# A change to a kernel

A Trainium2 kernel in raw Bass. Each change is traced through the code before it is run; then its result is given, and at the end why.

## The inputs

The reference program's inputs, by name, type and shape:

~~~text
L0_attn_x: float32 [2, 1024, 256]
L0_attn_Wq: float32 [256, 256]
L0_attn_Wk: float32 [256, 256]
L0_attn_Wv: float32 [256, 256]
L0_attn_Wo: float32 [256, 256]
L0_ffn_router_w: float32 [256, 16]
L0_ffn_W1: float32 [16, 256, 512]
L0_ffn_W2: float32 [16, 512, 256]
L1_attn_Wq_down: float32 [256, 48]
L1_attn_q_norm_w: float32 [48]
L1_attn_Wq_up: float32 [48, 2048]
L1_attn_Wq_rope: float32 [256, 1024]
L1_attn_Wkv_down: float32 [256, 64]
L1_attn_kv_norm_w: float32 [64]
L1_attn_Wk_up: float32 [64, 2048]
L1_attn_Wv_up: float32 [64, 2048]
L1_attn_Wk_rope: float32 [256, 1024]
L1_attn_Wout: float32 [2048, 256]
L1_ffn_base_w: float32 [256, 256]
L1_ffn_base_b: float32 [256]
L1_ffn_router_w: float32 [8, 256]
L1_ffn_router_b: float32 [8]
L1_ffn_lora_A: float32 [8, 256, 16]
L1_ffn_lora_B: float32 [8, 16, 256]
~~~

## The kernel

This version passes the check below. Parts that the changes do not touch are left out, as marked.

~~~python
from contextlib import ExitStack
import numpy as np
import concourse.bass as bass
from concourse import mybir
F32 = mybir.dt.float32
F32R = mybir.dt.float32r
I32 = mybir.dt.int32
U32 = mybir.dt.uint32
ALU = mybir.AluOpType
ACT = mybir.ActivationFunctionType
AX_X = mybir.AxisListType.X
AX_XY = mybir.AxisListType.XY
P = 128
BATCH, SEQ, D = 2, 1024, 256
NT = BATCH * SEQ // P
TB = SEQ // P
KD = D // P
LN_EPS = 1e-5
NE, FF, TOP = 16, 512, 2
# ... lines 20 to 27 stand in the diff
NG0 = H0 // HG
VW = 32
H1, RD, HD1, DQL, DKVL = 16, 64, 128, 48, 64
NP1 = H1 // 2
NLAT = DQL + DKVL
LEAST = -3.0e38
MLA_SCALE = float(HD1 + RD) ** -0.5
# ... lines 35 to 41 stand in the diff
C_FLOOR = C_EPS + 2
C_CNT = C_FLOOR + 1
C_END = C_CNT + TB
class Sem:
    def __init__(self, handle, each, rep, pool_dma):
        self.handle, self.base = handle, each * rep + (0 if pool_dma else 1)
    def at(self, n):
        return self.base + n
def bcast(ap, axis, n):
    ap = ap.unsqueeze(axis)
    shape = list(ap.shape)
    shape[axis] = n
    return ap.to_broadcast(shape)
class Core:
# ... lines 56 to 59 left out
    def sb(self, ctx, name, shape, dt=F32):
        return ctx.enter_context(self.nc.sbuf_tensor(name, shape, dt))
    def sem(self, name, each=0, rep=0, pool_dma=False):
        if name not in self.handles:
            self.handles[name] = self.ctx.enter_context(self.nc.semaphore(name))
            if not pool_dma:
                self.fresh.append(self.handles[name])
        return Sem(self.handles[name], each, rep, pool_dma)
    def credit(self, sp):
        for handle in self.fresh:
# ... lines 70 to 73 left out
def norm_stats_dve(dve, g, s_mv):
    for t in range(NT):
        dve.bn_aggr(g.MV[:, t, :], g.ST[:, t, :]).then_inc(s_mv.handle, 1)
def norm_sd_act(act, g, s_mv, s_sd):
    act.wait_ge(s_mv.handle, s_mv.at(NT))
    act.activation(g.SD[:, :], g.MV[:, :, 1], ACT.Sqrt, bias=g.C[:, C_EPS:C_EPS + 1]).then_inc(s_sd.handle, NB4)
def norm_rs_dve(dve, g, s_sd, s_rs):
    dve.wait_ge(s_sd.handle, s_sd.at(NB4))
    dve.reciprocal(g.RS[:, :], g.SD[:, :]).then_inc(s_rs.handle, NB4)
    dve.wait_ge(s_rs.handle, s_rs.at(NB4))
def part_sd_act(act, g, s_mv, s_sd, n):
    tiles = slice(n * NT // NB4, (n + 1) * NT // NB4)
    act.wait_ge(s_mv.handle, s_mv.at((n + 1) * NT // NB4))
    act.activation(g.SD[:, tiles], g.MV[:, tiles, 1], ACT.Sqrt, bias=g.C[:, C_EPS:C_EPS + 1]).then_inc(s_sd.handle, 1)
def part_rs_dve(dve, g, s_sd, s_rs, n):
    tiles = slice(n * NT // NB4, (n + 1) * NT // NB4)
    dve.wait_ge(s_sd.handle, s_sd.at(n + 1))
    dve.reciprocal(g.RS[:, tiles], g.SD[:, tiles]).then_inc(s_rs.handle, 1)
# ... lines 92 to 113 stand in the diff
    def __init__(self, g, rep):
        S = lambda name, each, **kind: g.sem("moe_" + name, each, rep, **kind)
        self.g = g
        self.s_yd = S("expert_out_stored", 16 * NTILE, pool_dma=True)
        self.s_in = [S(f"sums_loaded{n}", 32) for n in range(self.NG)]
        self.s_first, self.s_second, self.s_stats = S("first_added", NT), S("second_added", NT), S("row_stats", NT)
        self.rep = rep
# ... lines 121 to 123 left out
    def load(self, sp, groups):
        rows = lambda k: self.g.YG[k * NT * P:(k + 1) * NT * P, :].rearrange("(p t) d -> p t d", t=NT)
        sp.wait_ge(self.s_yd.handle, self.s_yd.at(16 * NTILE))
        for n in groups:
            tiles = slice(n * self.PER, (n + 1) * self.PER)
            ring = slice(n % 2 * self.PER, (n % 2 + 1) * self.PER)
            if n >= 2:
                sp.wait_ge(self.s_second.handle, self.s_second.at((n - 1) * self.PER))
            sp.dma_start(self.Y1[:, tiles, :], rows(0)[:, tiles, :]).then_inc(self.s_in[n].handle, 16)
            sp.dma_start(self.Y2[:, ring, :], rows(1)[:, tiles, :]).then_inc(self.s_in[n].handle, 16)
    def add(self, dve, q, s_mv):
        g = self.g
        tiles = range(2 * q, 2 * q + 2)
        dve.wait_ge(self.s_in[q // 2].handle, self.s_in[q // 2].at(32))
        for t in tiles:
            dve.scalar_tensor_tensor(g.X[:, t, :], self.Y1[:, t, :], g.GH[:, 0, t:t + 1], g.X[:, t, :], ALU.mult, ALU.add).then_inc(self.s_first.handle, 1)
        for t in tiles:
            dve.wait_ge(self.s_first.handle, self.s_first.at(t + 1))
            dve.scalar_tensor_tensor(g.X[:, t, :], self.Y2[:, t % (NT // 2), :], g.GH[:, 1, t:t + 1], g.X[:, t, :], ALU.mult, ALU.add).then_inc(self.s_second.handle, 1)
        for t in tiles:
            dve.wait_ge(self.s_second.handle, self.s_second.at(t + 1))
            dve.bn_stats(g.ST[:, t, :], g.X[:, t, :]).then_inc(self.s_stats.handle, 1)
# ... lines 146 to 155 stand in the diff
    s_max, s_idx = S("top_values", NT), S("top_experts", NT)
# ... lines 157 to 180 stand in the diff
        I8 = sb("I8", [P, NT, 8], U32)
        IF = sb("IF", [P, NT, 8])
        OH = sb("OH", [P, 2, NT, NE])
# ... lines 184 to 244 stand in the diff
                def then_wait(ins):
                    n[0] += 1
                    ins.then_inc(s_dve.handle, 1)
                    dve.wait_ge(s_dve.handle, s_dve.at(n[0]))
                norm_stats_dve(dve, g, s_mv)
                norm_rs_dve(dve, g, s_sd, s_rs)
# ... lines 251 to 258 stand in the diff
                        dve.max(M8[:, t, :], LG[:, t, :]).then_inc(s_max.handle, 1)
                    for t in range(BT * b, BT * (b + 1)):
                        dve.wait_ge(s_max.handle, s_max.at(t + 1))
# ... lines 262 to 270 stand in the diff
                    if b == 0:
                        dve.tensor_reduce(MS[:, 1, :], by_expert, AX_X, ALU.add).then_inc(s_sum.handle, 1)
                    else:
# ... lines 274 to 303 stand in the diff
                pad = NE // 2
                then_wait(dve.tensor_copy(TP[:, 0, pad:], TE[:, :]))
                src, dist = 0, 1
# ... lines 307 to 326 stand in the diff
                then_wait(dve.tensor_scalar(GA[:, :], GR[:, :], 0.5, None, ALU.mult))
                then_wait(dve.tensor_tensor(GB[:, :], GA[:, :], GE[:, :], ALU.mult))
                then_wait(dve.tensor_tensor(LO[:, :], IF[:, :, 0], IF[:, :, 1], ALU.is_lt))
                then_wait(dve.tensor_scalar(HI[:, :], LO[:, :], -1.0, 1.0, ALU.mult, ALU.add))
                then_wait(dve.tensor_tensor(PT[:, 0, :, 0], GA[:, :], LO[:, :], ALU.mult))
                then_wait(dve.tensor_tensor(PT[:, 0, :, 1], GB[:, :], HI[:, :], ALU.mult))
                then_wait(dve.tensor_tensor(PT[:, 1, :, 0], GA[:, :], HI[:, :], ALU.mult))
# ... lines 334 to 349 stand in the diff
                        dve.wait_ge(s_y.handle, s_y.at(2 * i))
                        dve.tensor_copy(HT[:, u], bank(4 + u)[:, :].rearrange("p (k s) -> p k s", s=P)).then_inc(s_thc.handle, 1)
                    for u in range(2):
# ... lines 353 to 360 stand in the diff
                for t in range(NT):
                    act.wait_ge(s_xtp.handle, s_xtp.at(t + 1))
                    if t >= BT:
                        act.wait_ge(s_lgp.handle, s_lgp.at(t - BT + 1))
                    act.copy(XT[:, t % BT], bank(t % 2)[:, 0:KD * P].rearrange("p (k s) -> p k s", s=P)).then_inc(s_xtc.handle, 1)
                    if t % BT == BT - 1:
# ... lines 367 to 374 stand in the diff
                with act.Fori(0, NTILE // 2) as i:
                    for u in range(2):
                        act.wait_ge(s_h.handle, s_h.at(2 * i + u + 1))
                        act.wait_ge(s_thp.handle, s_thp.at(2 * i))
                        act.activation(HS[:, u, :], bank(2 + u)[:, :], ACT.Silu).then_inc(s_hs.handle, 1)
                    for u in range(2):
                        act.wait_ge(s_y.handle, s_y.at(2 * i + u + 1))
                        act.wait_ge(s_yf.handle, s_yf.at(i))
                        act.copy(YS[:, u, :], bank(6 + u)[:, 0:D]).then_inc(s_yc.handle, 1)
            @block.tensor
# ... lines 385 to 391 stand in the diff
                    if t % BT == 0 and b >= 2:
                        pe.wait_ge(s_lgc.handle, s_lgc.at(b - 1))
                    for k in range(KD):
                        ins = pe.matmul(bank(2 + b % 2)[:, t % BT * NE:(t % BT + 1) * NE], XT[:, t % BT, k, :], RW[:, k, :], start=(k == 0), stop=(k == KD - 1))
                    ins.then_inc(s_lgp.handle, 1)
                def batch(b):
                    for t in range(BT * b, BT * (b + 1)):
                        pe.wait_ge(s_xn.handle, s_xn.at(t + 1))
# ... lines 400 to 407 left out
                def ranks(b):
                    pe.wait_ge(s_msk.handle, s_msk.at(b + 1))
                    if b:
                        pe.wait_ge(s_sum.handle, s_sum.at(b))
                    if b >= 2:
                        pe.wait_ge(s_pos.handle, s_pos.at(b - 1))
                    out = bank(4 + b % 2)[:, 0:BT * NE].rearrange("p (t e) -> p t e", e=NE)
                    pe.matmul(out, tri, MK[:, BT * b:BT * (b + 1), :], start=True, stop=False)
                    if b:
                        pe.matmul(out, one, bcast(MS[:, b, :], 1, BT), start=False, stop=False)
                    for a in range(BT - 1):
                        ins = pe.matmul(out[:, a + 1:BT, :], one, bcast(MK[:, BT * b + a, :], 1, BT - 1 - a), start=False, stop=(a == BT - 2))
                    ins.then_inc(s_cnt.handle, 1)
# ... lines 421 to 431 stand in the diff
                def slots_t(u, j, loads):
                    pe.wait_ge(s_xs[u].handle, s_xs[u].at(16 * loads))
                    for k in range(KD):
                        ins = pe.transpose(bank(u)[:, k * P:(k + 1) * P], XS[:, u, k * P:(k + 1) * P], ident)
                    ins.then_inc(s_tap.handle, 1)
                slots_t(0, 0, 1)
                slots_t(1, 1, 1)
                with pe.Fori(0, NTILE // 2) as i:
# ... lines 440 to 454 left out
                    for u in range(2):
                        pe.wait_ge(s_thc.handle, s_thc.at(2 * i + u + 1))
                        pe.wait_ge(s_yc.handle, s_yc.at(2 * i))
                        for k in range(KF):
                            ins = pe.matmul(bank(6 + u)[:, 0:D], HT[:, u, k, :], W2[:, experts[u], k, :], start=(k == 0), stop=(k == KF - 1))
# ... lines 460 to 483 stand in the diff
    s_mv, s_sd, s_rs = norm_sems(g, 1)
    s_xn, s_xtp, s_xtc, s_vp, s_vc = S("xn_tile"), S("xnT_in_psum"), S("xnT_copied"), S("values_in_psum"), S("values_copied")
    s_suf, s_lp, s_lc = S("later_tiles"), S("later_in_psum"), S("later_copied")
# ... lines 487 to 492 left out
    HB = SEQ // 2
# ... lines 494 to 538 left out
    with ExitStack() as ctx:
        sb = lambda name, shape, dt=F32: g.sb(ctx, "att_" + name, shape, dt)
        WQK, WV, WO = sb("Wqk", [P, KD, NG0, P]), sb("Wv", [P, KD, D]), sb("Wo", [P, KD, D])
        XNS, XT = sb("XNS", [P, 2, D]), sb("XT", [P, KD, BATCH * SEQ])
        VV, VS, LV = sb("VV", [P, NT, H0 * VW]), sb("VS", [P, TB - 2, D]), sb("LV", [P, TB, D])
        QT, KT = sb("QT", [P, 2, HG, SEQ], F32R), sb("KT", [P, 2, 2, SEQ], F32R)
        SH, SL = sb("SH", [P, SEQ]), sb("SL", [P, SEQ])
        PT, OT = sb("PT", [P, 2, HG, HB]), sb("OT", [P, HB])
# ... lines 547 to 553 left out
        bank, banks = g.bank, g.banks
        ident = g.C[:, C_ID:C_ID + P]
        one = g.C[:, C_ONE:C_ONE + P]
# ... lines 557 to 570 left out
        with nc.Block() as block:
# ... lines 572 to 592 left out
            def _(pool):
# ... lines 594 to 626 left out
                def out_rows(G, q):
# ... lines 628 to 828 left out
            def _(act):
# ... lines 830 to 884 left out
                ones = lambda n: bcast(one, 1, n)
# ... lines 886 to 926 left out
            def _(dve):
# ... lines 928 to 941 left out
                def low(G, half, src):
# ... lines 943 to 1033 left out
def lora_stage(nc, g, dram, rep, ahead=None):
    S = lambda name, each: g.sem("lora_" + name, each, rep)
    s_w = S("weights", 64)
    s_mv, s_sd, s_rs = norm_sems(g, 3 + 2 * rep)
    s_xn, s_xtp, s_xtc = S("xn_tile", NT), S("xnT_in_psum", NT), S("xnT_copied", NT)
# ... lines 1039 to 1042 left out
    NR = 4
    HT = NT // 2
    with ExitStack() as ctx:
        sb = lambda name, shape, dt=F32: g.sb(ctx, f"lora{rep}_{name}", shape, dt)
        WB, WL, BL, BI = sb("Wbase", [P, KD, D]), sb("Wlora", [P, KD, NL]), sb("B", [P, D]), sb("biases", [P, D + LE])
        XN, XT, HB = sb("XN", [P, NR, D]), sb("XT", [P, NT, KD, P]), sb("HB", [P, D])
        ML, LG = sb("ML", [P, NT, NL]), sb("LG", [P, NT, LE])
        MX, SH, EX, SM, RC, PB = sb("MX", [P, NT]), sb("SH", [P, NT, LE]), sb("EX", [P, NT, LE]), sb("SM", [P, NT]), sb("RC", [P, NT]), sb("PB", [P, NT, LE])
        M8, I8, IF = sb("M8", [P, NT, 8]), sb("I8", [P, NT, 8], U32), sb("IF", [P, NT, 8])
        OH, G1, G2, TS, TR, GT = sb("OH", [P, 2, NT, LE]), sb("G1", [P, NT, LE]), sb("G2", [P, NT, LE]), sb("TS", [P, NT]), sb("TR", [P, NT]), sb("GT", [P, NT, LE])
        GM, MT = sb("GM", [P, NR, LE * LR]), sb("MT", [P, NR, P])
        sums = g.sums.buffers(ctx) if ahead else None
        bank = g.bank
        ident = g.C[:, C_ID:C_ID + P]
        with nc.Block() as block:
# ... lines 1058 to 1196 left out
            def _(dve):
# ... lines 1198 to 1217 left out
                def then_wait(ins):
                    n[0] += 1
                    ins.then_inc(s_step.handle, 1)
                    dve.wait_ge(s_step.handle, s_step.at(n[0]))
                def routed(h):
                    ts = slice(h * HT, (h + 1) * HT)
                    dve.wait_ge(s_mid.handle, s_mid.at((h + 1) * HT))
                    then_wait(dve.tensor_tensor(LG[:, ts, :], ML[:, ts, LE * LR:NL], bcast(BI[:, D:D + LE], 1, HT), ALU.add))
                    then_wait(dve.tensor_reduce(MX[:, ts], LG[:, ts, :], AX_X, ALU.max))
                    then_wait(dve.tensor_tensor(SH[:, ts, :], LG[:, ts, :], bcast(MX[:, ts], 2, LE), ALU.subtract))
                    dve.wait_ge(s_e.handle, s_e.at(h + 1))
                    then_wait(dve.tensor_reduce(SM[:, ts], EX[:, ts, :], AX_X, ALU.add))
                    then_wait(dve.reciprocal(RC[:, ts], SM[:, ts]))
                    then_wait(dve.tensor_tensor(PB[:, ts, :], EX[:, ts, :], bcast(RC[:, ts], 2, LE), ALU.mult))
                    for t in range(h * HT, (h + 1) * HT):
                        dve.max(M8[:, t, :], PB[:, t, :]).then_inc(s_max.handle, 1)
                    for t in range(h * HT, (h + 1) * HT):
                        dve.wait_ge(s_max.handle, s_max.at(t + 1))
                        dve.max_index(I8[:, t, :], M8[:, t, :], PB[:, t, :]).then_inc(s_idx.handle, 1)
                    dve.wait_ge(s_idx.handle, s_idx.at((h + 1) * HT))
                    then_wait(dve.tensor_copy(IF[:, ts, :], I8[:, ts, :]))
                    iota = bcast(g.C[:, C_IOTA:C_IOTA + LE], 1, HT)
                    for k in range(2):
                        then_wait(dve.tensor_tensor(OH[:, k, ts], iota, bcast(IF[:, ts, k], 2, LE), ALU.is_equal))
                    then_wait(dve.tensor_tensor(G1[:, ts, :], OH[:, 0, ts], bcast(M8[:, ts, 0], 2, LE), ALU.mult))
                    then_wait(dve.tensor_tensor(G2[:, ts, :], OH[:, 1, ts], bcast(M8[:, ts, 1], 2, LE), ALU.mult))
                    then_wait(dve.tensor_tensor(SH[:, ts, :], G1[:, ts, :], G2[:, ts, :], ALU.add))
                    then_wait(dve.tensor_tensor(TS[:, ts], M8[:, ts, 0], M8[:, ts, 1], ALU.add))
                    then_wait(dve.reciprocal(TR[:, ts], TS[:, ts]))
                    then_wait(dve.tensor_scalar(TS[:, ts], TR[:, ts], LORA_SCALE, None, ALU.mult))
                    then_wait(dve.tensor_tensor(GT[:, ts, :], SH[:, ts, :], bcast(TS[:, ts], 2, LE), ALU.mult))
# ... lines 1249 to 1275 left out
class LatentWeights:
    def __init__(self, nc, g, ctx, up):
        S = lambda name: g.sem("mla_" + name)
        self.s_w, self.s_w2, self.s_gk = S("weights"), S("up_weights"), S("key_map_zeroed")
        self.s_abp, self.s_abc, self.s_wdl = S("absorbed_in_psum"), S("absorbed_copied"), S("down_low")
        self.s_wp, self.s_wh, self.s_wl = S("pair_weights"), S("pair_weights_high"), S("pair_weights_low")
        sb = lambda name, shape, dt=F32: g.sb(ctx, "mla_" + name, shape, dt)
# ... lines 1283 to 1288 left out
        self.GH, self.GL = sb("GH", [DKVL, P], F32R), sb("GL", [DKVL, P], F32R)
        self.WQT, self.WKT, self.WVT = (g.sb(up, "mla_" + n, [P, H1, m]) for n, m in (("WqT", DQL), ("WkT", DKVL), ("WvT", DKVL)))
        self.WOU, self.WD = g.sb(up, "mla_Wout", [P, H1, D]), g.sb(up, "mla_Wdown", [P, KD, NLAT])
def mla_stage(nc, g, dram, up):
    S = lambda name: g.sem("mla_" + name)
    s_fill, s_made = S("rows_filled"), S("filled")
    s_mv, s_sd, s_rs = norm_sems(g, 4)
    s_xn, s_xtp, s_xth, s_xtl = S("xn_tile"), S("xnT_in_psum"), S("xnT_high"), S("xnT_low")
# ... lines 1297 to 1308 left out
    HB = SEQ // 2
# ... lines 1310 to 1312 left out
    A, B, C = 0, 1, 7
# ... lines 1314 to 1330 left out
    with ExitStack() as ctx:
        sb = lambda name, shape, dt=F32: g.sb(ctx, "mla_" + name, shape, dt)
        WN, WDH, WDL, RO = up.WN, up.WDH, up.WDL, up.RO
        GK, UV, WP, WH, WL, GH, GL = up.GK, up.UV, up.WP, up.WH, up.WL, up.GH, up.GL
        bank, banks = g.bank, g.banks
        ident = g.C[:, C_ID:C_ID + P]
        one = g.C[:, C_ONE:C_ONE + DKVL]
# ... lines 1338 to 1343 left out
        SH, SL = sb("SH", [P, 3, HB]), sb("SL", [P, 3, HB])
        PT, PS = sb("PT", [P, 3, 2 * HB]), sb("PS", [P, 2 * HB])
        OT = sb("OT", [P, HB])
# ... lines 1347 to 1366 left out
        with nc.Block() as block:
# ... lines 1368 to 1763 left out
            def _(dve):
# ... lines 1765 to 1767 left out
                for b in range(BATCH):
# ... lines 1769 to 1941 left out
                    for i in range(TB):
                        if b + 1 < BATCH:
                            if i == TB - 3:
                                block_max(after, 0)
# ... lines 1946 to 1952 stand in the diff
            g.credit(sp)
            sp.dma_start(out.rearrange("b (t p) d -> p (b t) d", p=P), g.X[:, :, :]).then_inc(s_out.handle, 16)
            sp.wait_ge(s_out.handle, s_out.at(16))
def macaron_program(nc, dram, out, stages="mamlLl"):
    with ExitStack() as ctx:
        g = Core(nc, ctx)
        g.X = g.sb(ctx, "X", [P, NT, D])
        g.C = g.sb(ctx, "C", [P, C_END])
        g.ST = g.sb(ctx, "ST", [P, NT, 6])
        g.MV = g.sb(ctx, "MV", [P, NT, 2])
# ... lines 1963 to 1981 stand in the diff
            attention_stage(nc, g, dram)
        if stages.count("m") > 1:
            experts(1)
        with ExitStack() as held:
            with ExitStack() as up:
# ... lines 1987 to 1992 left out
def shape_constants():
# ... lines 1994 to 2006 left out
    cos, sin = np.cos(ang).astype(np.float32), np.sin(ang).astype(np.float32)
    rope = np.stack([np.tile(cos.T, (4, 1)), np.tile(sin.T, (4, 1))], 1)
    return c, np.ascontiguousarray(rope)
def lay_out(a):
    f = np.ascontiguousarray
# ... lines 2012 to 2017 stand in the diff
    heads = lambda w: w.reshape(D, NG0, HG // 2, 2, DH0).transpose(0, 1, 3, 4, 2).reshape(D, NG0, HG * DH0)
    r["Wqk"] = f(chunks(np.concatenate([heads(a["L0_attn_Wq"]), heads(a["L0_attn_Wk"])], 2).reshape(D, -1)).reshape(P, KD, NG0, P))
# ... lines 2020 to 2036 left out
def kernel(**inputs):
# ... lines 2038 to 2040 left out
    arrays, dram = {}, {}
    for name, a in lay_out({k: np.asarray(v) for k, v in inputs.items()}).items():
        arrays[f"in_{name}_dram"] = a
        dram[name] = nc.dram_tensor(f"in_{name}_dram", a.shape, F32, kind="ExternalInput").ap()
# ... lines 2045 to 2048 left out
~~~

## The check

Each version is built for the chip and then run in the instruction-level simulator with its race detector on. The run must end, and the outputs must be finite and agree with the reference within bounds. A version can fail by a data race, a semaphore race, a deadlock, NaN or inf, wrong values, a read of memory that it has not written, or a refusal by the build. The simulator fills memory that was never written with NaN and refuses most reads of bytes that still belong to an earlier tile. The race detector takes semaphore waits and drains, with what follows from them, as order. Queue order serves between TensorE's matmuls and transposes, except in the row-tile case below; on another engine it does not order a compute instruction's write after an earlier compute instruction's read, whatever the distance. It also counts as data races, when nothing orders them, two engines on one PSUM bank and 32-partition quadrant, reads included; two matmuls from different row tiles of one tiling mode into one bank and quadrant; and two Pool instructions in which different Q7 cores both read or both write the same 16 partitions, the cores being counted from each operand's start partition. A wait on an engine's compute instruction covers its earlier compute instructions. Most reads of SBUF or PSUM bytes last written under another tensor's name are refused, padding included.

## Change 1, to the kernel above

~~~diff
--- before.py
+++ after.py
@@ -20,8 +20,6 @@
 KF = FF // P
 NTILE = 48
 assert NTILE >= NT * TOP + NE - 1 and NTILE % 2 == 0
-ROWS = NT * P + P
-DX = D + 2
 NB4 = 4
 H0, DH0 = 16, 16
 HG = 4
@@ -35,7 +33,7 @@
 RMS_EPS = 1e-6
 LE, LR = 8, 16
 LORA_SCALE = 2.0
-MOE_STEPS = 58
+MOE_STEPS = 84
 LORA_STEPS = 32
 C_ID, C_ONE, C_TRI, C_LOW, C_IOTA, C_TILE = 0, 128, 256, 384, 512, 528
 C_EPS = C_TILE + NTILE + 2
@@ -92,22 +90,26 @@
     dve.wait_ge(s_rs.handle, s_rs.at(n + 1))
 def normalize(dve, g, out, t):
     return dve.tensor_scalar(out, g.X[:, t, :], g.MV[:, t, 0:1], g.RS[:, bass.ds(t, 1)], ALU.subtract, ALU.mult)
-def load_stage(nc, g, dram):
-    s_in = g.sem("x_moved", 16, 0)
+def load_stage(nc, g, dram, expert_loads):
+    s_in = [g.sem(f"x_loaded{n}") for n in range(NB4)]
     s_c = g.sem("loaded_constants")
     with nc.Block() as block:
         @block.sync
         def _(sp):
             g.credit(sp)
-            sp.dma_start(g.X[:, :, :], dram["x"].rearrange("(t p) d -> p t d", p=P)).then_inc(s_in.handle, 16)
+            for n in range(NB4):
+                tiles = slice(n * NT // NB4, (n + 1) * NT // NB4)
+                sp.dma_start(g.X[:, tiles, :], dram["x"].rearrange("(t p) d -> p t d", p=P)[:, tiles, :]).then_inc(s_in[n].handle, 16)
             sp.dma_start(g.C[:, :], dram["const"]).then_inc(s_c.handle, 16)
+            expert_loads(sp)
             sp.wait_ge(s_c.handle, s_c.at(16))
         @block.vector
         def _(dve):
             dve.memset(g.Z[:, :], 0.0)
-            dve.wait_ge(s_in.handle, s_in.at(16))
-            with dve.Fori(0, NT) as t:
-                dve.bn_stats(g.ST[:, t, :], g.X[:, t, :])
+            for n in range(NB4):
+                dve.wait_ge(s_in[n].handle, s_in[n].at(16))
+                for t in range(n * NT // NB4, (n + 1) * NT // NB4):
+                    dve.bn_stats(g.ST[:, t, :], g.X[:, t, :])
 class ExpertSums:
     NG = 4
     PER = NT // NG
@@ -146,10 +148,21 @@
         for t in tiles:
             dve.wait_ge(self.s_stats.handle, self.s_stats.at(t + 1))
             dve.bn_aggr(g.MV[:, t, :], g.ST[:, t, :]).then_inc(s_mv.handle, 1)
+def expert_weights(g, dram, rep):
+    S = lambda name, each: g.sem("moe_" + name, each, rep)
+    s_rw, s_w1, s_w2 = S("loaded_router", 32), S("loaded_W1", 64), S("loaded_W2", 64)
+    def load(sp):
+        sp.dma_start(g.RW[:, :, :], dram["router_w"]).then_inc(s_rw.handle, 16)
+        sp.dma_start(g.LANES[:, :], dram["lanes"]).then_inc(s_rw.handle, 16)
+        for e in range(0, NE, 4):
+            sp.dma_start(g.W1[:, e:e + 4], dram["W1"][:, e:e + 4]).then_inc(s_w1.handle, 16)
+        for e in range(0, NE, 4):
+            sp.dma_start(g.W2[:, e:e + 4], dram["W2"][:, e:e + 4]).then_inc(s_w2.handle, 16)
+    return load
 def moe_stage(nc, g, dram, rep):
     S = lambda name, each, **kind: g.sem("moe_" + name, each, rep, **kind)
     s_w1, s_w2 = S("loaded_W1", 64), S("loaded_W2", 64)
-    s_rw = S("loaded_router", 16)
+    s_rw = S("loaded_router", 32)
     s_mv, s_sd, s_rs = norm_sems(g, 2 * rep)
     s_xn, s_xtp, s_xtc = S("xn_tile", NT), S("xnT_in_psum", NT), S("xnT_copied", NT)
     s_lgp, s_lgc = S("logits_in_psum", NT), S("logits_copied", NB4)
@@ -157,24 +170,22 @@
     s_dve = S("routing_step", MOE_STEPS)
     s_gap, s_exp = S("gap", 1), S("gap_exp", 1)
     s_msk, s_sum, s_cnt, s_tot = S("mask", NB4), S("pairs_so_far", NB4), S("ranks_in_psum", NB4), S("totals_in_psum", 1)
-    s_pos, s_ei, s_ri, s_e2 = S("slots", NB4), S("tile_experts", 1), S("tile_rows", 1), S("tile_experts_doubled", 1)
-    s_tz, s_zt = S("tail_rows", 1), S("tails_zeroed", 16 * NE + 16)
-    s_sc = S("rows_scattered", 32 * NT, pool_dma=True)
-    s_xs = [S(f"slots_loaded{u}", 16 * (NTILE // 2 + 1)) for u in range(2)]
+    s_pos, s_ei = S("ranks_read", NB4), S("tile_experts", 1)
+    s_ln, s_tl, s_map = S("lane_ones", NB4), S("tile_rows", NB4), S("slot_map_in_psum", 1)
+    s_xr, s_gi, s_di = S("rows_stored", 16 * NB4), S("slot_rows", 1), S("out_rows", 1)
+    s_xs = [S(f"slots_loaded{u}", 16 * (NTILE // 2 + 1), pool_dma=True) for u in range(2)]
     s_tap, s_tac = S("slotsT_in_psum", NTILE + 2), S("slotsT_copied", NTILE + 2)
     s_h, s_hs = S("hidden_in_psum", NTILE), S("hidden", NTILE)
     s_thp, s_thc = S("hiddenT_in_psum", NTILE), S("hiddenT_copied", NTILE)
     s_y, s_yc = S("expert_out_in_psum", NTILE), S("expert_out_copied", NTILE)
     s_yd = S("expert_out_stored", 16 * NTILE, pool_dma=True)
-    s_yf, s_df, s_di = S("expert_out_free", NTILE // 2), S("out_row", NTILE + 2), S("out_row_index", NTILE + 2)
-    s_pl, s_zr = S("places", 2), S("empty_rows", 2)
+    s_yf = S("expert_out_free", NTILE // 2)
     g.sums = ExpertSums(g, rep)
     BT = NT // NB4
     AHEAD = 2
     with ExitStack() as ctx:
         sb = lambda name, shape, dt=F32: g.sb(ctx, f"moe{rep}_{name}", shape, dt)
-        W2 = sb("W2", [P, NE, KF, D])
-        RW = sb("RW", [P, KD, NE])
+        RW, W2 = g.RW, g.W2
         XT = sb("XT", [P, BT, KD, P])
         LG = sb("LG", [P, NT, NE])
         M8 = sb("M8", [P, NT, 8])
@@ -184,61 +195,43 @@
         MK = sb("MK", [P, NT, NE])
         MB = sb("MB", [P, NE])
         MS = sb("MS", [P, NB4 + 1, NE])
-        BASE = sb("BASE", [P, NE])
-        SL = sb("SL", [P, NT, NE])
+        KI = sb("KI", [P, 2, NT])
         PT = sb("PT", [P, 2, NT, NE])
         PF = sb("PF", [P, 2, NT])
-        PI, GH = sb("PI", [P, 2, NT], I32), g.GH
-        PC, E2, DF, DI = sb("PC", [P, 1]), sb("E2", [P, NTILE + 2]), sb("DF", [P, NTILE + 2]), sb("DI", [P, NTILE + 2], I32)
+        RI, QI = (sb(n, [P, 2, NT], I32) for n in ("RI", "QI"))
+        QF, LF, JB, JF, R = (sb(n, [P, 2, NT]) for n in ("QF", "LF", "JB", "JF", "R"))
+        TH = sb("TH", [P, 2, NT, NTILE + 2], F32R)
+        MN, MA, HB, ZR, ZD, S1, S2, DUM = (sb(n, [P, NTILE + 2]) for n in ("MN", "MA", "HB", "ZR", "ZD", "S1", "S2", "DUM"))
+        GI, DI = (sb(n, [P, NTILE + 2], I32) for n in ("GI", "DI"))
+        PC, DC = sb("PC", [P, 1]), sb("DC", [P, 2])
         LO, HI, GA, GB = (sb(n, [P, NT]) for n in ("LO", "HI", "GA", "GB"))
+        GH = g.GH
         NI = sb("NI", [P, NE], I32)
         NI2 = sb("NI2", [P, NE], I32)
-        TE = sb("TE", [P, NE])
+        TE, TX = sb("TE", [P, NE]), sb("TX", [P, NE])
         TP = sb("TP", [P, 2, NE // 2 + NE])
-        TZF, TZ = sb("TZF", [1, NE]), sb("TZ", [1, NE], I32)
         CM, EF = sb("CM", [P, NTILE + 2, NE]), sb("EF", [P, NTILE + 2])
-        EC, ES, R1, R2, R3 = (sb(n, [1, NTILE + 2]) for n in ("EC", "ES", "R1", "R2", "R3"))
-        EI, RI = (sb(n, [1, NTILE + 2], I32) for n in ("EI", "RI"))
+        EC, EI = sb("EC", [1, NTILE + 2]), sb("EI", [1, NTILE + 2], I32)
         GP = sb("GP", [P, NT])
         GE = sb("GE", [P, NT])
         GS = sb("GS", [P, NT])
         GR = sb("GR", [P, NT])
-        XS = sb("XS", [P, 2, DX])
+        with ExitStack() as early:
+            LH = g.sb(early, f"moe{rep}_LH", [P, 2, NT, P], F32R)
+        XS = sb("XS", [P, 2, D])
         ST = sb("ST", [P, 2, KD, P])
         HS = sb("HS", [P, 2, FF])
         HT = sb("HT", [P, 2, KF, P])
         YS = sb("YS", [P, 2, D])
         bank = g.bank
-        def zero_tails(engine, first, end):
-            engine.wait_ge(s_tz.handle, s_tz.at(1))
-            with engine.Fori(first, end) as e:
-                row = engine.value_load(TZ[0:1, bass.ds(e, 1)], min_val=0, max_val=NE * ROWS - P)
-                engine.dma_start(g.XG[bass.ds(row, P), :], g.ZX[:, :]).then_inc(s_zt.handle, 16)
+        rank_view = lambda b: bank(4 + b % 2)[:, 0:BT * NE].rearrange("p (t e) -> p t e", e=NE)
+        slot_map = bank(7)[:, 0:NTILE + 2]
         with nc.Block(no_gpsimd_drain=True) as block:
             @block.sync
             def _(sp):
                 g.credit(sp)
-                sp.dma_start(RW[:, :, :], dram["router_w"]).then_inc(s_rw.handle, 16)
-                for e in range(0, NE, 4):
-                    sp.dma_start(g.W1[:, e:e + 4], dram["W1"][:, e:e + 4]).then_inc(s_w1.handle, 16)
-                for e in range(0, NE, 4):
-                    sp.dma_start(W2[:, e:e + 4], dram["W2"][:, e:e + 4]).then_inc(s_w2.handle, 16)
-                sp.wait_ge(s_zr.handle, s_zr.at(2))
-                sp.dma_start(g.XG[NE * ROWS:NE * ROWS + P, :], g.ZX[:, :]).then_inc(s_zt.handle, 16)
-                zero_tails(sp, 0, NE // 2)
-                sp.wait_ge(s_ri.handle, s_ri.at(1))
-                sp.wait_ge(s_zt.handle, s_zt.at(16 * NE + 16))
-                sp.wait_ge(s_sc.handle, s_sc.at(32 * NT))
-                def load_slots(u, j):
-                    row = sp.value_load(RI[0:1, bass.ds(j, 1)], min_val=0, max_val=NE * ROWS)
-                    sp.dma_start(XS[:, u, :], g.XG[bass.ds(row, P), :]).then_inc(s_xs[u].handle, 16)
-                for u in range(2):
-                    load_slots(u, u)
-                with sp.Fori(0, NTILE // 2) as i:
-                    for u in range(2):
-                        sp.wait_ge(s_tap.handle, s_tap.at(2 * i + u + 1))
-                        sp.wait_ge(s_di.handle, s_di.at(2 * i + u + 1))
-                        load_slots(u, 2 * i + u + 2)
+                if rep:
+                    expert_weights(g, dram, rep)(sp)
             @block.vector
             def _(dve):
                 n = [0]
@@ -251,8 +244,8 @@
                 iota = g.C[:, C_IOTA:C_IOTA + NE]
                 def normalized(b):
                     for t in range(BT * b, BT * (b + 1)):
-                        normalize(dve, g, g.XN[:, t, 0:D], t).then_inc(s_xn.handle, 1)
-                def routed(b):
+                        normalize(dve, g, g.XN[:, t, :], t).then_inc(s_xn.handle, 1)
+                def chosen(b):
                     ts = slice(BT * b, BT * (b + 1))
                     dve.wait_ge(s_lgc.handle, s_lgc.at(b + 1))
                     for t in range(BT * b, BT * (b + 1)):
@@ -262,9 +255,10 @@
                         dve.max_index(I8[:, t, :], M8[:, t, :], LG[:, t, :]).then_inc(s_idx.handle, 1)
                     dve.wait_ge(s_idx.handle, s_idx.at(BT * (b + 1)))
                     then_wait(dve.tensor_copy(IF[:, ts, :], I8[:, ts, :]))
-                    dve.tensor_tensor(g.XN[:, ts, D + 1], IF[:, ts, 0], IF[:, ts, 1], ALU.add)
+                    dve.tensor_tensor(KI[:, 0, ts], IF[:, ts, 0], IF[:, ts, 1], ALU.min)
+                    then_wait(dve.tensor_tensor(KI[:, 1, ts], IF[:, ts, 0], IF[:, ts, 1], ALU.max))
                     for k in range(2):
-                        then_wait(dve.tensor_tensor(OH[:, k, ts], bcast(iota, 1, BT), bcast(IF[:, ts, k], 2, NE), ALU.is_equal))
+                        then_wait(dve.tensor_tensor(OH[:, k, ts], bcast(iota, 1, BT), bcast(KI[:, k, ts], 2, NE), ALU.is_equal))
                     dve.tensor_tensor(MK[:, ts, :], OH[:, 0, ts], OH[:, 1, ts], ALU.add).then_inc(s_msk.handle, 1)
                     dve.wait_ge(s_msk.handle, s_msk.at(b + 1))
                     by_expert = MK[:, ts, :].rearrange("p t e -> p e t")
@@ -274,30 +268,40 @@
                         then_wait(dve.tensor_reduce(MB[:, :], by_expert, AX_X, ALU.add))
                         dve.wait_ge(s_sum.handle, s_sum.at(b))
                         dve.tensor_tensor(MS[:, b + 1, :], MS[:, b, :], MB[:, :], ALU.add).then_inc(s_sum.handle, 1)
+                def lanes_of(b):
+                    ts = slice(BT * b, BT * (b + 1))
                     dve.wait_ge(s_cnt.handle, s_cnt.at(b + 1))
-                    then_wait(dve.tensor_tensor(SL[:, ts, :], bank(4 + b % 2)[:, 0:BT * NE].rearrange("p (t e) -> p t e", e=NE),
-                                                bcast(BASE[:, :], 1, BT), ALU.add))
-                    then_wait(dve.tensor_tensor(PT[:, :, ts], OH[:, :, ts], bcast(SL[:, ts, :], 1, 2), ALU.mult))
+                    dve.tensor_tensor(PT[:, :, ts], OH[:, :, ts], bcast(rank_view(b), 1, 2), ALU.mult).then_inc(s_pos.handle, 1)
+                    dve.wait_ge(s_pos.handle, s_pos.at(b + 1))
                     then_wait(dve.tensor_reduce(PF[:, :, ts], PT[:, :, ts], AX_X, ALU.add))
-                    dve.tensor_copy(PI[:, :, ts], PF[:, :, ts]).then_inc(s_pos.handle, 1)
-                then_wait(dve.tensor_scalar(BASE[:, :], iota, float(ROWS), None, ALU.mult))
-                then_wait(dve.memset(TP[:, :, :], 0.0))
-                dve.memset(g.ZX[:, 0:D], 0.0).then_inc(s_zr.handle, 1)
-                dve.memset(g.ZX[:, D + 1:DX], 1000.0)
-                dve.tensor_scalar(PC[:, :], g.C[:, C_CNT:C_CNT + 1], -1.0 / P, (SEQ - 1.0) / P, ALU.mult, ALU.add).then_inc(s_pl.handle, 1)
-                dve.wait_ge(s_pl.handle, s_pl.at(1))
-                dve.tensor_scalar(g.XN[:, :, D], g.C[:, C_TILE:C_TILE + NT], 1.0 / (NT * P), PC[:, 0:1], ALU.mult, ALU.add).then_inc(s_pl.handle, 1)
-                dve.tensor_scalar(g.ZX[:, D:D + 1], PC[:, :], 1.0 / NT, float(TOP), ALU.mult, ALU.add).then_inc(s_zr.handle, 1)
+                    then_wait(dve.tensor_copy(RI[:, :, ts], PF[:, :, ts]))
+                    then_wait(dve.tensor_scalar(QI[:, :, ts], RI[:, :, ts], 7, None, ALU.arith_shift_right))
+                    then_wait(dve.tensor_copy(QF[:, :, ts], QI[:, :, ts]))
+                    then_wait(dve.scalar_tensor_tensor(LF[:, :, ts], QF[:, :, ts], -float(P), PF[:, :, ts], ALU.mult, ALU.add))
+                    for k in range(2):
+                        ins = dve.tensor_tensor(LH[:, k, ts, :], bcast(g.LANES[:, :], 1, BT), bcast(LF[:, k, ts], 2, P), ALU.is_equal)
+                    ins.then_inc(s_ln.handle, 1)
+                def slot_constants():
+                    low, tile = g.C[:, C_CNT:C_CNT + 1], g.C[:, C_TILE:C_TILE + NTILE // 2 + 1]
+                    then_wait(dve.memset(TP[:, :, :], 0.0))
+                    then_wait(dve.tensor_scalar(PC[:, :], low, -float(NT), NT * (SEQ - 1.0) + 1.0, ALU.mult, ALU.add))
+                    then_wait(dve.tensor_scalar(R[:, 0, :], g.C[:, C_TILE:C_TILE + NT], 1.0, PC[:, 0:1], ALU.mult, ALU.add))
+                    then_wait(dve.tensor_scalar(R[:, 1, :], R[:, 0, :], -1.0, None, ALU.mult))
+                    for u in range(2):
+                        then_wait(dve.tensor_scalar(DC[:, u:u + 1], low, -1.0, SEQ + TOP * NT * P + u * P, ALU.mult, ALU.add))
+                        then_wait(dve.tensor_scalar(DUM.rearrange("p (a u) -> p u a", u=2)[:, u, :], tile, 0.0, DC[:, u:u + 1], ALU.mult, ALU.add))
                 for b in range(AHEAD):
                     normalized(b)
+                slot_constants()
                 for b in range(NB4):
-                    routed(b)
+                    chosen(b)
+                    if b:
+                        lanes_of(b - 1)
                     if b + AHEAD < NB4:
                         normalized(b + AHEAD)
+                dve.tensor_tensor(GP[:, :], M8[:, :, 1], M8[:, :, 0], ALU.subtract).then_inc(s_gap.handle, 1)
                 dve.wait_ge(s_tot.handle, s_tot.at(1))
                 totals = bank(6)[:, 0:NE]
-                then_wait(dve.tensor_tensor(TZF[:, :], totals[0:1, :], BASE[0:1, :], ALU.add))
-                dve.tensor_copy(TZ[:, :], TZF[:, :]).then_inc(s_tz.handle, 1)
                 then_wait(dve.tensor_scalar(NI[:, :], totals, float(P - 1), None, ALU.add))
                 then_wait(dve.tensor_scalar(NI2[:, :], NI[:, :], 7, None, ALU.arith_shift_right))
                 then_wait(dve.tensor_copy(TE[:, :], NI2[:, :]))
@@ -307,20 +311,36 @@
                 while dist < NE:
                     then_wait(dve.tensor_tensor(TP[:, 1 - src, pad:], TP[:, src, pad:], TP[:, src, pad - dist:pad - dist + NE], ALU.add))
                     src, dist = 1 - src, 2 * dist
-                then_wait(dve.tensor_tensor(CM[:, :, :], bcast(TP[:, src, pad:], 1, NTILE + 2),
-                                            bcast(g.C[:, C_TILE:C_TILE + NTILE + 2], 2, NE), ALU.is_le))
+                then_wait(dve.tensor_tensor(TX[:, :], TP[:, src, pad:], TE[:, :], ALU.subtract))
+                then_wait(dve.tensor_tensor(PT[:, :, :], OH[:, :, :], bcast(bcast(TX[:, :], 1, NT), 1, 2), ALU.mult))
+                then_wait(dve.tensor_reduce(JB[:, :, :], PT[:, :, :], AX_X, ALU.add))
+                lanes_of(NB4 - 1)
+                then_wait(dve.tensor_tensor(JF[:, :, :], JB[:, :, :], QF[:, :, :], ALU.add))
+                tiles = g.C[:, C_TILE:C_TILE + NTILE + 2]
+                for b in range(NB4):
+                    ts = slice(BT * b, BT * (b + 1))
+                    ones = CM.rearrange("p j e -> p (j e)").rearrange("p (u k t j) -> p u k t j", u=2, k=2, t=BT)[:, b % 2]
+                    for k in range(2):
+                        ins = dve.tensor_tensor(ones[:, k], bcast(tiles, 1, BT), bcast(JF[:, k, ts], 2, NTILE + 2), ALU.is_equal)
+                    then_wait(ins)
+                    for k in range(2):
+                        ins = dve.tensor_tensor(TH[:, k, ts, :], ones[:, k], bcast(R[:, k, ts], 2, NTILE + 2), ALU.mult)
+                    ins.then_inc(s_tl.handle, 1)
+                dve.wait_ge(s_tl.handle, s_tl.at(NB4))
+                then_wait(dve.tensor_tensor(CM[:, :, :], bcast(TP[:, src, pad:], 1, NTILE + 2), bcast(tiles, 2, NE), ALU.is_le))
                 then_wait(dve.tensor_reduce(EF[:, :], CM[:, :, :], AX_X, ALU.add))
                 then_wait(dve.tensor_scalar(EC[:, :], EF[0:1, :], float(NE - 1), None, ALU.min))
                 dve.tensor_copy(EI[:, :], EC[:, :]).then_inc(s_ei.handle, 1)
-                then_wait(dve.tensor_tensor(CM[0:1, :, :], CM[0:1, :, :], bcast(TE[0:1, :], 1, NTILE + 2), ALU.mult))
-                then_wait(dve.tensor_reduce(ES[:, :], CM[0:1, :, :], AX_X, ALU.add))
-                then_wait(dve.tensor_tensor(R1[:, :], g.C[0:1, C_TILE:C_TILE + NTILE + 2], ES[:, :], ALU.subtract))
-                then_wait(dve.tensor_scalar(R2[:, :], R1[:, :], float(P), None, ALU.mult))
-                then_wait(dve.scalar_tensor_tensor(R3[:, :], EF[0:1, :], float(ROWS), R2[:, :], ALU.mult, ALU.add))
-                then_wait(dve.tensor_scalar(R1[:, :], R3[:, :], float(NE * ROWS), None, ALU.min))
-                dve.tensor_copy(RI[:, :], R1[:, :]).then_inc(s_ri.handle, 1)
-                dve.tensor_scalar(E2[:, :], EF[:, :], float(NE - 1), 2.0, ALU.min, ALU.mult).then_inc(s_e2.handle, 1)
-                dve.tensor_tensor(GP[:, :], M8[:, :, 1], M8[:, :, 0], ALU.subtract).then_inc(s_gap.handle, 1)
+                dve.wait_ge(s_map.handle, s_map.at(1))
+                then_wait(dve.tensor_scalar(MN[:, :], slot_map, -1.0, None, ALU.mult))
+                then_wait(dve.tensor_tensor(MA[:, :], slot_map, MN[:, :], ALU.max))
+                dve.tensor_scalar(GI[:, :], MA[:, :], 1.0, -1.0, ALU.max, ALU.add).then_inc(s_gi.handle, 1)
+                then_wait(dve.tensor_scalar(HB[:, :], MN[:, :], 0.5, float(NT * P), ALU.is_gt, ALU.mult))
+                then_wait(dve.tensor_scalar(ZR[:, :], MA[:, :], 0.5, None, ALU.is_lt))
+                then_wait(dve.tensor_tensor(ZD[:, :], ZR[:, :], DUM[:, :], ALU.mult))
+                then_wait(dve.tensor_tensor(S1[:, :], MA[:, :], HB[:, :], ALU.add))
+                then_wait(dve.tensor_tensor(S2[:, :], S1[:, :], ZD[:, :], ALU.add))
+                dve.tensor_scalar(DI[:, :], S2[:, :], -1.0, None, ALU.add).then_inc(s_di.handle, 1)
                 dve.wait_ge(s_exp.handle, s_exp.at(1))
                 then_wait(dve.tensor_scalar(GS[:, :], GE[:, :], 1.0, None, ALU.add))
                 then_wait(dve.reciprocal(GR[:, :], GS[:, :]))
@@ -334,16 +354,9 @@
                 then_wait(dve.tensor_tensor(PT[:, 1, :, 1], GB[:, :], LO[:, :], ALU.mult))
                 then_wait(dve.tensor_tensor(GH[:, :, :], PT[:, :, :, 0], PT[:, :, :, 1], ALU.add))
                 assert n[0] == MOE_STEPS, n[0]
-                def out_row(u, j):
-                    dve.scalar_tensor_tensor(DF[:, bass.ds(j, 1)], XS[:, u, D + 1:DX], E2[:, bass.ds(j, 1)], XS[:, u, D:D + 1], ALU.is_lt, ALU.add).then_inc(s_df.handle, 1)
-                    dve.wait_ge(s_df.handle, s_df.at(j + 1))
-                    dve.tensor_scalar(DI[:, bass.ds(j, 1)], DF[:, bass.ds(j, 1)], float(NT * P), None, ALU.mult).then_inc(s_di.handle, 1)
-                dve.wait_ge(s_e2.handle, s_e2.at(1))
                 for u in range(2):
                     dve.wait_ge(s_tap.handle, s_tap.at(u + 1))
                     dve.tensor_copy(ST[:, u], bank(u)[:, 0:KD * P].rearrange("p (k s) -> p k s", s=P)).then_inc(s_tac.handle, 1)
-                    dve.wait_ge(s_xs[u].handle, s_xs[u].at(16))
-                    out_row(u, u)
                 with dve.Fori(0, NTILE // 2) as i:
                     for u in range(2):
                         dve.wait_ge(s_thp.handle, s_thp.at(2 * i + u + 1))
@@ -353,8 +366,6 @@
                         dve.wait_ge(s_tap.handle, s_tap.at(2 * i + u + 3))
                         dve.wait_ge(s_h.handle, s_h.at(2 * i + u + 1))
                         dve.tensor_copy(ST[:, u], bank(u)[:, 0:KD * P].rearrange("p (k s) -> p k s", s=P)).then_inc(s_tac.handle, 1)
-                        dve.wait_ge(s_xs[u].handle, s_xs[u].at(16 * (i + 2)))
-                        out_row(u, 2 * i + u + 2)
             @block.scalar
             def _(act):
                 norm_sd_act(act, g, s_mv, s_sd)
@@ -367,8 +378,9 @@
                         b = t // BT
                         act.wait_ge(s_lgp.handle, s_lgp.at(t + 1))
                         act.copy(LG[:, t - BT + 1:t + 1, :].rearrange("p t e -> p (t e)"), bank(2 + b % 2)[:, 0:BT * NE]).then_inc(s_lgc.handle, 1)
+                        act.wait_ge(s_xn.handle, s_xn.at(t + 1))
+                        act.dma_start(g.XR.rearrange("(p t) d -> p t d", t=NT)[:, t - BT + 1:t + 1, :], g.XN[:, t - BT + 1:t + 1, :]).then_inc(s_xr.handle, 16)
                 nc.scalar.preload_act_table(ACT.Exp)
-                zero_tails(act, NE // 2, NE)
                 act.wait_ge(s_gap.handle, s_gap.at(1))
                 act.activation(GE[:, :], GP[:, :], ACT.Exp).then_inc(s_exp.handle, 1)
                 nc.scalar.preload_act_table(ACT.Silu)
@@ -385,7 +397,7 @@
             def _(pe):
                 ident = g.C[:, C_ID:C_ID + P]
                 tri, one = g.C[:, C_TRI:C_TRI + P], g.C[:, C_ONE:C_ONE + P]
-                pe.wait_ge(s_rw.handle, s_rw.at(16))
+                pe.wait_ge(s_rw.handle, s_rw.at(32))
                 def logits_of(t):
                     b = t // BT
                     pe.wait_ge(s_xtc.handle, s_xtc.at(t + 1))
@@ -421,11 +433,19 @@
                 for b in range(AHEAD):
                     batch(b)
                 for b in range(NB4):
+                    if b == NB4 - 1:
+                        pe.wait_ge(s_sum.handle, s_sum.at(NB4))
+                        pe.matmul(bank(6)[:, 0:NE], one, MS[:, NB4, :], start=True, stop=True).then_inc(s_tot.handle, 1)
                     ranks(b)
                     if b + AHEAD < NB4:
                         batch(b + AHEAD)
-                pe.wait_ge(s_sum.handle, s_sum.at(NB4))
-                pe.matmul(bank(6)[:, 0:NE], one, MS[:, NB4, :], start=True, stop=True).then_inc(s_tot.handle, 1)
+                for b in range(NB4):
+                    pe.wait_ge(s_ln.handle, s_ln.at(b + 1))
+                    pe.wait_ge(s_tl.handle, s_tl.at(b + 1))
+                    for k in range(2):
+                        for t in range(BT * b, BT * (b + 1)):
+                            ins = pe.matmul(slot_map, LH[:, k, t, :], TH[:, k, t, :], start=(b == 0 and k == 0 and t == 0), stop=(b == NB4 - 1 and k == 1 and t == NT - 1))
+                ins.then_inc(s_map.handle, 1)
                 pe.wait_ge(s_w1.handle, s_w1.at(64))
                 pe.wait_ge(s_w2.handle, s_w2.at(64))
                 pe.wait_ge(s_ei.handle, s_ei.at(1))
@@ -460,24 +480,25 @@
                         ins.then_inc(s_y.handle, 1)
             @block.gpsimd
             def _(pool):
-                for t in range(NT):
-                    if t % BT == 0:
-                        pool.wait_ge(s_pos.handle, s_pos.at(t // BT + 1))
-                        pool.wait_ge(s_xn.handle, s_xn.at(t + BT))
-                        pool.wait_ge(s_pl.handle, s_pl.at(2))
-                    for k in range(2):
-                        pool.indirect_dma_start(g.XG, bass.IndirectOffsetOnAxis(PI[:, k, t:t + 1], 0),
-                                                g.XN[:, t, :], None).then_inc(s_sc.handle, 16)
-                for j in range(NTILE):
-                    if j:
-                        pool.wait_ge(s_yd.handle, s_yd.at(16 * j))
-                        if j % 2 == 0:
-                            pool.sem_inc(s_yf.handle, 1)
-                    pool.wait_ge(s_di.handle, s_di.at(j + 1))
-                    pool.wait_ge(s_yc.handle, s_yc.at(j + 1))
-                    pool.indirect_dma_start(g.YG, bass.IndirectOffsetOnAxis(DI[:, j:j + 1], 0), YS[:, j % 2, :], None).then_inc(s_yd.handle, 16)
-                pool.wait_ge(s_yd.handle, s_yd.at(16 * NTILE))
-                pool.sem_inc(s_yf.handle, 1)
+                def gather(j):
+                    pool.indirect_dma_start(XS[:, j % 2, :], None, g.XR, bass.IndirectOffsetOnAxis(GI[:, j:j + 1], 0)).then_inc(s_xs[j % 2].handle, 16)
+                pool.wait_ge(s_xr.handle, s_xr.at(16 * NB4))
+                pool.wait_ge(s_gi.handle, s_gi.at(1))
+                for j in range(2):
+                    gather(j)
+                for j in range(2, 4):
+                    pool.wait_ge(s_tap.handle, s_tap.at(j - 1))
+                    gather(j)
+                pool.wait_ge(s_di.handle, s_di.at(1))
+                for i in range(NTILE // 2):
+                    for j in range(2 * i + 4, min(2 * i + 6, NTILE + 2)):
+                        pool.wait_ge(s_tap.handle, s_tap.at(j - 1))
+                        gather(j)
+                    for j in range(2 * i, 2 * i + 2):
+                        pool.wait_ge(s_yc.handle, s_yc.at(j + 1))
+                        pool.indirect_dma_start(g.YG, bass.IndirectOffsetOnAxis(DI[:, j:j + 1], 0), YS[:, j % 2, :], None).then_inc(s_yd.handle, 16)
+                    pool.wait_ge(s_yd.handle, s_yd.at(32 * (i + 1)))
+                    pool.sem_inc(s_yf.handle, 1)
 def attention_stage(nc, g, dram):
     S = lambda name, **kind: g.sem("att_" + name, **kind)
     s_w, s_fill, s_afill, s_c, s_zero = S("weights"), S("filled"), S("filled_by_act"), S("masks"), S("max_rows_cleared")
@@ -1946,7 +1967,7 @@
                             maxima(after, beside(i))
                         updated(b, i)
 def store_stage(nc, g, out):
-    s_out = g.sem("x_moved", 16, 1)
+    s_out = g.sem("x_moved")
     with nc.Block() as block:
         @block.sync
         def _(sp):
@@ -1963,19 +1984,21 @@
         g.SD = g.sb(ctx, "SD", [P, NT])
         g.Z = g.sb(ctx, "Z", [P, D])
         g.RS = g.sb(ctx, "RS", [P, NT])
-        g.XG = nc.dram_tensor("slots_in", [NE * ROWS + P, DX], F32, kind="Internal").ap()
-        g.YG = nc.dram_tensor("slots_out", [TOP * NT * P + P, D], F32, kind="Internal").ap()
+        g.XR = nc.dram_tensor("rows_in", [NT * P, D], F32, kind="Internal").ap()
+        g.YG = nc.dram_tensor("rows_out", [TOP * NT * P + 2 * P, D], F32, kind="Internal").ap()
         PS = ctx.enter_context(nc.psum_tensor("PS", [P, 8, 512], F32))
         g.bank = lambda n: PS[:, n, :]
         g.banks = lambda n, m: PS[:, n:n + m, :].rearrange("p b c -> p (b c)")
         g.GH = g.sb(ctx, "GH", [P, 2, NT])
         def experts(rep):
             with ExitStack() as moe:
-                g.XN = g.sb(moe, f"XN{rep}", [P, NT, DX])
-                g.ZX = g.sb(moe, f"ZX{rep}", [P, DX])
+                g.XN = g.sb(moe, f"XN{rep}", [P, NT, D])
                 g.W1 = g.sb(moe, f"W1_{rep}", [P, NE, KD, FF])
+                g.W2 = g.sb(moe, f"W2_{rep}", [P, NE, KF, D])
+                g.RW = g.sb(moe, f"RW{rep}", [P, KD, NE])
+                g.LANES = g.sb(moe, f"lanes{rep}", [P, P])
                 if rep == 0:
-                    load_stage(nc, g, dram)
+                    load_stage(nc, g, dram, expert_weights(g, dram, rep))
                 moe_stage(nc, g, dram, rep)
         experts(0)
         if "a" in stages:
@@ -2012,6 +2035,7 @@
     chunks = lambda w: w.reshape(w.shape[0] // P, P, -1).transpose(1, 0, 2)
     const, rope = shape_constants()
     r = {"const": const, "rope": rope, "x": f(a["L0_attn_x"].reshape(BATCH * SEQ, D))}
+    r["lanes"] = f(np.tile(np.arange(P, dtype=np.float32), (P, 1)))
     r["router_w"] = f(chunks(a["L0_ffn_router_w"]))
     r["W1"] = f(a["L0_ffn_W1"].reshape(NE, KD, P, FF).transpose(2, 0, 1, 3))
     r["W2"] = f(a["L0_ffn_W2"].reshape(NE, KF, P, D).transpose(2, 0, 1, 3))
~~~

### Trace

1. Hunks in order.
 - Constants: `ROWS`, `DX` go; `MOE_STEPS` 58 to 84.
 - `load_stage`: x in four DMAs on `x_loaded0..3`, static `bn_stats` loops, `expert_loads(sp)` added.
 - `expert_weights`: issues router, `LANES`, W1 and W2 loads; `s_rw` counts 32.
 - `moe_stage` semaphores: `s_ln`, `s_tl`, `s_map`, `s_xr`, `s_gi` new; `s_xs` becomes a Pool DMA semaphore.
 - Buffers: `KI`, `TH`, `LH` (freed early, then overlaid), `DUM`, `GI`, `DI`; bank 7 becomes `slot_map`.
 - SP slot loads and tail zeroing go.
 - DVE: `chosen`, `lanes_of`, `slot_constants`, map decoding.
 - Act: stores `XN` to `XR`. PE: totals before the last `ranks`, then 128 map matmuls. Pool: gathers from `XR`, scatters to `YG` in pairs.
 - `store_stage`: `x_moved` with no offset. `XR`, `YG`, `W2`, `RW`, `LANES` are made in the program.

2. Does the assert on `MOE_STEPS` hold? `chosen` takes 4 steps per batch plus one for b>0: 19. `lanes_of` takes 5 by 4: 20, total 39. `slot_constants` takes 4+4: 47. NI, NI2, TE, the TP copy and four doublings: 55. TX, PT, JB, JF: 59. Four `ones`: 63. CM, EF, EC: 66. MN, MA: 68. HB, ZR, ZD, S1, S2: 73. GS, GR and nine gate steps: 84. It matches.

3. Semaphore creation and credit. `expert_weights(g, dram, rep)` runs as an argument, so its handles are fresh before `g.credit(sp)` in `load_stage`; `moe_stage` finds them again by name. For rep 0, `s_rw.at(32)` is 33: credit plus two DMAs. For rep 1 the base is 33 and the target 65. `s_in[n].at(16)` is 17, one DMA per semaphore. `x_moved` is now first made in the store stage, credited there, target 17. All counts are full totals.

4. Space, in bytes. X 16384, C 589*4=2356, ST 384, MV 128, SD 64, Z 1024, RS 64, GH 128: 20532. XN 16384, W1 65536, W2 65536, RW 128, LANES 512 bring 168628. The stage buffers before LH: XT 4096, LG 1024, M8/I8/IF 1536, OH 2048, MK 1024, MB and MS 384, KI 128, PT 2048, PF/RI/QI 384, five arrays 640, TH 6400, eight of 200, GI/DI 400, PC/DC 12, LO..GB 256, NI/NI2 128, TE/TX 128, TP 192, CM 3200, EF/EC/EI 600, GP..GR 256: 26484. LH is 2*16*128*4=16384. The sum is 211496; the Trainium skill's SBUF page puts usable space at about 208 KiB, 212992. Rounding each tensor up to 32 bytes adds about 376, leaving about 1100. XS, ST, HS, HT, YS take 14336, inside LH's extent. It fits, though narrowly, and `Core.__init__` is left out.

5. Overlay: can XS and its neighbours be written while PE still reads LH? `s_map` is raised by the last map matmul; DVE waits for it, raises `s_gi` after MA, and Pool waits `s_gi.at(1)` before `gather(0)`. ST, HS, HT and YS are written only after transposes or matmuls that follow. LH is fully written for both k and all t before each batch's matmuls through `s_ln`, whose wait covers the k=0 write.

6. Batch order. DVE runs chosen(0), normalized(2), chosen(1), lanes_of(0), normalized(3), chosen(2), lanes_of(1), chosen(3), lanes_of(2). PE runs ranks(0), batch(2), ranks(1), batch(3), ranks(2), totals, ranks(3). lanes_of(0) needs only ranks(0). ranks(2) needs `s_pos.at(1)` from lanes_of(0). Totals need `s_sum.at(4)` from chosen(3). ranks(3) needs `s_pos.at(2)` from lanes_of(1). DVE waits `s_tot` after lanes_of(2), then lanes_of(3) after ranks(3). No cycle appears. Bank 4/5 reuse is held by the PT read that raises `s_pos`.

7. CM as scratch: 50*16=800 elements equals 2*2*4*50. Is overwriting half 0 at b=2 ordered after TH's reads at b=0? TH at b=0 has no wait of its own, but `then_wait(ins)` at b=1 waits on a later DVE instruction and so covers those reads. The later CM write follows `s_tl.at(NB4)`. PT in lanes_of(3) follows the waited JB reduction. Those hazards close.

8. Values. The old PC gives 16*(1023-low) as the row base, so low is 1023-p, and R[0]=16p+t+1, at most 2048. `tri` ranks were zero-based slots before, so QF=rank>>7 and LF=rank mod 128. `slot_map[s,j]` sums one signed R per occupied slot. KI orders the two experts, so positive means the lower expert and YG rows 0..2047, negative the upper, through HB=2048. GH multiplies GA by LO and GB by HI for row 0, the lower expert, in agreement. An empty slot gives GI=0 and DI=4096+p+128u, within 4352 rows. Integers to 2048 need eleven significant bits; what F32R keeps the Trainium skill does not say. An odd value near 2047 is the tightest case. The count of 50 moving columns is even.

9. Operands: `rank_view` is the only PSUM input of its instruction; `slot_map` likewise. Broadcast patterns have at most three free dims, as OH does. `DUM.rearrange` with 50=25*2 matches the 25-column `tile`. Pool touches no PSUM.

10. PSUM bank 7: PE writes the map, DVE reads MN and MA after `s_map`. The first y matmul into bank 7 follows hidden work on gathered slots, which follow `s_gi`, which follows MA. Bank 6's total is read before `s_ei`, for which PE waits.

11. Gather loop. j=2 waits `s_tap.at(1)`, j=3 `at(2)`; i=0 takes j=4,5 at 3 and 4; i=11 takes 26,27; i=22 takes 48,49; i=23 takes none. That is 50 gathers, 25 per parity, against `16*(NTILE//2+1)`. Each waits for the transpose of j-2, hence for the previous gather on that semaphore to have landed, so no two are in flight on one semaphore.

12. Scatter pairs: two are in flight on `s_yd`, but the wait is the full `32*(i+1)`, last 768. Do they share rows? Real rows are unique and dummy rows differ by u. YS is rewritten only after `s_yf.at(i)`, raised after pair i-1 landed. Pool's `s_tap.at(2i+4)` in trip i comes from PE trip i, whose slots were gathered in trip i-1. PE lines 440 to 454 are left out; the printed waits `s_yc.at(2*i)` and `s_thc` need no later Pool work.

13. XR: four Act DMAs each wait `s_xn.at(t+1)`; Pool waits all 64 before gathering. The removed `s_xs` waits on DVE served `out_row`, which is gone too.

14. Weighing: no fault was found. The riskiest access is the gather into XS over LH, closed by `pool.wait_ge(s_gi.handle, s_gi.at(1))`. The remaining doubts are the narrow space margin and F32R exactness. The forecast is a pass.

Verdict before the run: it passes the check (chance of passing: 83 in 100).

### Result

The version failed with a semaphore race.

~~~text
SemaphoreRace: PE (I-612) waits for semaphore $111 moe_xn_tile >= 2, which can be met by SP (I-118) (incremented it to 1), DVE (I-177) (incremented it to 2) and also by DVE (I-177) (incremented it to 2), DVE (I-178) (incremented it to 3), DVE (I-179) (incremented it to 4), DVE (I-180) (incremented it to 5), DVE (I-181) (incremented it to 6), DVE (I-182) (incremented it to 7), DVE (I-183) (incremented it to 8), DVE (I-184) (incremented it to 9): on hardware the wait may pass after either.
~~~

## Trying a fix

PE's first `s_xn` wait, `at(1)` = 2, should count SP's credit (I-118, to 1) and normalize I-177 (to 2). I-177 to I-184 are the eight of `AHEAD` times `BT`, ending at 9. Nothing orders them after I-118, so two can pass the wait uncredited. Before the change, `then_wait` on BASE, through the likely later credit of `s_dve`, preceded `normalized`, and PE's router wait followed a load issued after the credits. The change moved `normalized` first and the rep 0 load into `load_stage`. Moving `slot_constants` up leaves `s_cnt` open: `ranks(1)` no longer follows DVE's first `s_cnt` wait. One SP increment after `g.credit(sp)`, counted in `s_rw`, lets both DVE and PE follow every credit, without another semaphore.

~~~diff
--- before.py
+++ after.py
@@ -151,5 +151,5 @@
 def expert_weights(g, dram, rep):
     S = lambda name, each: g.sem("moe_" + name, each, rep)
-    s_rw, s_w1, s_w2 = S("loaded_router", 32), S("loaded_W1", 64), S("loaded_W2", 64)
+    s_rw, s_w1, s_w2 = S("loaded_router", 33), S("loaded_W1", 64), S("loaded_W2", 64)
     def load(sp):
         sp.dma_start(g.RW[:, :, :], dram["router_w"]).then_inc(s_rw.handle, 16)
@@ -163,5 +163,5 @@
     S = lambda name, each, **kind: g.sem("moe_" + name, each, rep, **kind)
     s_w1, s_w2 = S("loaded_W1", 64), S("loaded_W2", 64)
-    s_rw = S("loaded_router", 32)
+    s_rw = S("loaded_router", 33)
     s_mv, s_sd, s_rs = norm_sems(g, 2 * rep)
     s_xn, s_xtp, s_xtc = S("xn_tile", NT), S("xnT_in_psum", NT), S("xnT_copied", NT)
@@ -231,4 +231,5 @@
             def _(sp):
                 g.credit(sp)
+                sp.sem_inc(s_rw.handle, 1)
                 if rep:
                     expert_weights(g, dram, rep)(sp)
@@ -240,4 +241,5 @@
                     ins.then_inc(s_dve.handle, 1)
                     dve.wait_ge(s_dve.handle, s_dve.at(n[0]))
+                dve.wait_ge(s_rw.handle, s_rw.at(33))
                 norm_stats_dve(dve, g, s_mv)
                 norm_rs_dve(dve, g, s_sd, s_rs)
@@ -398,5 +400,5 @@
                 ident = g.C[:, C_ID:C_ID + P]
                 tri, one = g.C[:, C_TRI:C_TRI + P], g.C[:, C_ONE:C_ONE + P]
-                pe.wait_ge(s_rw.handle, s_rw.at(32))
+                pe.wait_ge(s_rw.handle, s_rw.at(33))
                 def logits_of(t):
                     b = t // BT
~~~

Rep 0 waits for 34: one credit, 32 from two loads and SP's new increment. Rep 1 starts from 34 and waits for 67. Both are full totals, so DVE and PE start after all credits, and Act and Pool follow through their first waits. SP waits for neither, so no cycle arises. No space or semaphore is added. The remaining risk is a second fault hidden until now, such as F32R values or the narrow space margin. Chance of passing: 80 in 100.

The patched version passed the check.

The pass confirms that the order after SP's credits suffices; it was not run on a chip. The patch adds more order than needed: DVE now also waits for both router loads in each rep. That `s_cnt` would stay open after moving `slot_constants`, and that credits run in creation order, rest on left-out lines of `credit`. PE's changed wait was not tested alone.

## Why change 1 failed

The rule is the check's, as its message states it: different sets of increments must not be able to meet one wait. The remaining DVE wait on `s_rs` does not help, because `norm_sems` is called before `s_xn` is made. By the code's arithmetic the credit adds only 1, so PE cannot pass before one DVE increment: tile 0 is ready either way, and only the checker objects. For this wait the patch therefore serves the check alone.

The trace in hindsight. Step 3 went wrong with "All counts are full totals." It tested DMA counts only; `s_xn` is waited at every `t + 1`, partial values beside an SP credit. It treated the credit as arithmetic and never asked what orders it before another engine's first increment.

Step 6 began its DVE list at `chosen(0)`, so it skipped `normalized(0)`, `normalized(1)` and `slot_constants()`, where the order changed. The diff shows the removed `then_wait` on `BASE` ahead of that loop and the new `slot_constants()` after it; together with the rep 0 load moved into `load_stage`, that was enough to foresee the report.

Step 1's "128 map matmuls" is a miscount that did not matter here: the loops over `NB4`, two values of k and `BT` tiles issue 4 * 2 * 4 = 32. Recounted, step 2's 84, step 4's 211496 and 14336 bytes, and step 12's 768 are right. Step 14 named the wrong riskiest place.

To carry over. When a change moves an engine's first waits after its first increments, and a semaphore also takes an initial credit from another engine, check that some earlier wait still orders that credit before those increments or before the wait on that semaphore, or that every increment a wait did not count is ordered after that wait.
